# Finer interleaving of attention and expert matmuls on the tensor engine: scores with P·V by head pairs, and the expert down projection split by output half

A Trainium2 kernel in raw Bass, reviewed for correctness before it was run.

## The reference

~~~python
import numpy as np
import jax
import jax.numpy as jnp
def _softmax(x, axis=-1):
    return jax.nn.softmax(x, axis=axis)
def _gelu(x):
    return jax.nn.gelu(x, approximate=True)
def _silu(x):
    return jax.nn.silu(x)
def _sigmoid(x):
    return jax.nn.sigmoid(x)
def _layernorm(x, axis=-1, eps=1e-05):
    m = jnp.mean(x, axis=axis, keepdims=True)
    v = jnp.var(x, axis=axis, keepdims=True)
    return (x - m) / jnp.sqrt(v + eps)
def _scatter_add(tgt, idx, src, axis=0):
    return tgt.at[idx].add(src)
def _segment_sum(src, seg, n):
    return jax.ops.segment_sum(src, seg, n)
kernel_name = 'mk_adaln_d1_jaxref_r4_2e6611'
def setup_inputs(seed: int=0):
    np.random.seed(seed)
    _w = jnp.asarray
    def _L0_attn_setup():
        import jax, jax.numpy as jnp
        import numpy as np
        DIM = 256
        NUM_HEADS = 16
        HD = DIM // NUM_HEADS
        ROPE_DIM = 64
        ROPE_BASE = 10000.0
        def _apply_rope(t):
            D = t.shape[-1]
            N = t.shape[2]
            pos = jnp.arange(N, dtype=t.dtype)
            inv = 1.0 / ROPE_BASE ** (jnp.arange(0, D, 2, dtype=t.dtype) / D)
            freqs = pos[:, None] * inv[None, :]
            cos = jnp.cos(freqs)[None, None]
            sin = jnp.sin(freqs)[None, None]
            e = t[..., 0::2]
            o = t[..., 1::2]
            eo = e * cos - o * sin
            oo = e * sin + o * cos
            return jnp.stack([eo, oo], axis=-1).reshape(t.shape)
        key = jax.random.key(seed)
        ks = jax.random.split(key, 5)
        B, N = (2, 512)
        s = 0.02
        return {'x': jax.random.normal(ks[0], (B, N, DIM), dtype=jnp.float32), 'qkv_w': jax.random.normal(ks[1], (3 * DIM, DIM), dtype=jnp.float32) * s, 'qkv_b': jax.random.normal(ks[2], (3 * DIM,), dtype=jnp.float32) * s, 'proj_w': jax.random.normal(ks[3], (DIM, DIM), dtype=jnp.float32) * s, 'proj_b': jax.random.normal(ks[4], (DIM,), dtype=jnp.float32) * s}
    _L0_attn_in = _L0_attn_setup()
    def _L0_ffn_setup():
        import jax, jax.numpy as jnp
        import numpy as np
        H = 256
        M = 128
        E = 16
        TOP_K = 4
        N_GROUP = 4
        TOPK_GROUP = 2
        SCALE = 2.5
        B, S = (2, 256)
        def _gate(x2d, gate_kernel, gate_bias):
            n = x2d.shape[0]
            logits = jnp.dot(x2d.astype(jnp.float32), gate_kernel.astype(jnp.float32))
            scores = jax.nn.sigmoid(logits)
            scores_for_choice = scores + gate_bias
            group_scores = scores_for_choice.reshape(n, N_GROUP, E // N_GROUP)
            top2 = jax.lax.top_k(group_scores, k=2)[0]
            group_sum = jnp.sum(top2, axis=-1)
            group_idx = jax.lax.top_k(group_sum, k=TOPK_GROUP)[1]
            group_mask = jnp.zeros_like(group_sum).at[jnp.arange(n)[:, None], group_idx].set(1.0)
            score_mask = jnp.repeat(group_mask[:, :, None], E // N_GROUP, axis=2).reshape(n, E)
            masked_scores = jnp.where(score_mask > 0, scores_for_choice, 0.0)
            topk_weight, topk_idx = jax.lax.top_k(masked_scores, k=TOP_K)
            topk_weight = topk_weight / (jnp.sum(topk_weight, axis=-1, keepdims=True) + 1e-20)
            topk_weight = topk_weight * SCALE
            return (topk_idx, topk_weight)
        key = jax.random.key(seed)
        ks = jax.random.split(key, 9)
        sc_h = 1.0 / np.sqrt(H)
        sc_m = 1.0 / np.sqrt(M)
        return {'hidden_states': jax.random.normal(ks[0], (B, S, H), jnp.float32), 'gate_kernel': jax.random.normal(ks[1], (H, E), jnp.float32) * sc_h, 'gate_bias': jax.random.normal(ks[2], (E,), jnp.float32) * 0.01, 'w_gate': jax.random.normal(ks[3], (E, H, M), jnp.float32) * sc_h, 'w_up': jax.random.normal(ks[4], (E, H, M), jnp.float32) * sc_h, 'w_down': jax.random.normal(ks[5], (E, M, H), jnp.float32) * sc_m, 'sw_gate': jax.random.normal(ks[6], (H, 2 * M), jnp.float32) * sc_h, 'sw_up': jax.random.normal(ks[7], (H, 2 * M), jnp.float32) * sc_h, 'sw_down': jax.random.normal(ks[8], (2 * M, H), jnp.float32) * (1.0 / np.sqrt(2 * M))}
    _L0_ffn_in = _L0_ffn_setup()
    _L0_c = _w((lambda *s: np.random.randn(*s).astype(np.float32) * 0.05)(16, 256))
    _L0_wmod = _w((lambda *s: np.random.randn(*s).astype(np.float32) * 0.05)(256, 6 * 256) * 256 ** (-0.5))
    _d = {'L0_attn_x': _L0_attn_in['x'], 'L0_attn_qkv_w': _L0_attn_in['qkv_w'], 'L0_attn_qkv_b': _L0_attn_in['qkv_b'], 'L0_attn_proj_w': _L0_attn_in['proj_w'], 'L0_attn_proj_b': _L0_attn_in['proj_b'], 'L0_ffn_gate_kernel': _L0_ffn_in['gate_kernel'], 'L0_ffn_gate_bias': _L0_ffn_in['gate_bias'], 'L0_ffn_w_gate': _L0_ffn_in['w_gate'], 'L0_ffn_w_up': _L0_ffn_in['w_up'], 'L0_ffn_w_down': _L0_ffn_in['w_down'], 'L0_ffn_sw_gate': _L0_ffn_in['sw_gate'], 'L0_ffn_sw_up': _L0_ffn_in['sw_up'], 'L0_ffn_sw_down': _L0_ffn_in['sw_down'], 'L0_c': _L0_c, 'L0_wmod': _L0_wmod}
    _x0 = _d['L0_attn_x']
    _d['L0_attn_x'] = jax.random.normal(jax.random.fold_in(jax.random.key(seed), 1), (16, 512, 256), dtype=_x0.dtype)
    del _x0
    return _d
def reference(L0_attn_x, L0_attn_qkv_w, L0_attn_qkv_b, L0_attn_proj_w, L0_attn_proj_b, L0_ffn_gate_kernel, L0_ffn_gate_bias, L0_ffn_w_gate, L0_ffn_w_up, L0_ffn_w_down, L0_ffn_sw_gate, L0_ffn_sw_up, L0_ffn_sw_down, L0_c, L0_wmod):
    def _L0_attn_ref(x, qkv_w, qkv_b, proj_w, proj_b):
        import jax, jax.numpy as jnp
        import numpy as np
        DIM = 256
        NUM_HEADS = 16
        HD = DIM // NUM_HEADS
        ROPE_DIM = 64
        ROPE_BASE = 10000.0
        def _apply_rope(t):
            D = t.shape[-1]
            N = t.shape[2]
            pos = jnp.arange(N, dtype=t.dtype)
            inv = 1.0 / ROPE_BASE ** (jnp.arange(0, D, 2, dtype=t.dtype) / D)
            freqs = pos[:, None] * inv[None, :]
            cos = jnp.cos(freqs)[None, None]
            sin = jnp.sin(freqs)[None, None]
            e = t[..., 0::2]
            o = t[..., 1::2]
            eo = e * cos - o * sin
            oo = e * sin + o * cos
            return jnp.stack([eo, oo], axis=-1).reshape(t.shape)
        B, N, C = x.shape
        H, D = (NUM_HEADS, HD)
        scale = D ** (-0.5)
        qkv = x @ qkv_w.T + qkv_b
        qkv = qkv.reshape(B, N, 3, H, D).transpose(2, 0, 3, 1, 4)
        q, k, v = (qkv[0], qkv[1], qkv[2])
        q = jnp.concatenate([_apply_rope(q[..., :ROPE_DIM]), q[..., ROPE_DIM:]], axis=-1)
        k = jnp.concatenate([_apply_rope(k[..., :ROPE_DIM]), k[..., ROPE_DIM:]], axis=-1)
        attn = jnp.einsum('bhnd,bhmd->bhnm', q, k) * scale
        attn = jax.nn.softmax(attn, axis=-1)
        out = jnp.einsum('bhnm,bhmd->bhnd', attn, v)
        out = out.transpose(0, 2, 1, 3).reshape(B, N, C)
        return out @ proj_w.T + proj_b
    def _L0_ffn_ref(hidden_states, gate_kernel, gate_bias, w_gate, w_up, w_down, sw_gate, sw_up, sw_down):
        import jax, jax.numpy as jnp
        import numpy as np
        H = 256
        M = 128
        E = 16
        TOP_K = 4
        N_GROUP = 4
        TOPK_GROUP = 2
        SCALE = 2.5
        B, S = (2, 256)
        def _gate(x2d, gate_kernel, gate_bias):
            n = x2d.shape[0]
            logits = jnp.dot(x2d.astype(jnp.float32), gate_kernel.astype(jnp.float32))
            scores = jax.nn.sigmoid(logits)
            scores_for_choice = scores + gate_bias
            group_scores = scores_for_choice.reshape(n, N_GROUP, E // N_GROUP)
            top2 = jax.lax.top_k(group_scores, k=2)[0]
            group_sum = jnp.sum(top2, axis=-1)
            group_idx = jax.lax.top_k(group_sum, k=TOPK_GROUP)[1]
            group_mask = jnp.zeros_like(group_sum).at[jnp.arange(n)[:, None], group_idx].set(1.0)
            score_mask = jnp.repeat(group_mask[:, :, None], E // N_GROUP, axis=2).reshape(n, E)
            masked_scores = jnp.where(score_mask > 0, scores_for_choice, 0.0)
            topk_weight, topk_idx = jax.lax.top_k(masked_scores, k=TOP_K)
            topk_weight = topk_weight / (jnp.sum(topk_weight, axis=-1, keepdims=True) + 1e-20)
            topk_weight = topk_weight * SCALE
            return (topk_idx, topk_weight)
        orig_shape = hidden_states.shape
        x = hidden_states.reshape(-1, orig_shape[-1])
        topk_idx, topk_weight = _gate(x, gate_kernel, gate_bias)
        onehot = (topk_idx[:, :, None] == jnp.arange(E)[None, None, :]).astype(topk_weight.dtype)
        combine = jnp.einsum('nke,nk->ne', onehot, topk_weight)
        g = jnp.einsum('nh,ehm->enm', x, w_gate)
        u = jnp.einsum('nh,ehm->enm', x, w_up)
        inter = jax.nn.silu(g) * u
        y_e = jnp.einsum('enm,emh->enh', inter, w_down)
        y = jnp.einsum('ne,enh->nh', combine, y_e)
        shared = jnp.dot(jax.nn.silu(jnp.dot(x, sw_gate)) * jnp.dot(x, sw_up), sw_down)
        return (y + shared).reshape(orig_shape)
    x = L0_attn_x
    mod = (_silu(L0_c) @ L0_wmod).reshape(L0_c.shape[0], 6, 1, -1)
    sa, ca, ga, sb, cb, gb = (mod[:, 0], mod[:, 1], mod[:, 2], mod[:, 3], mod[:, 4], mod[:, 5])
    ga = (2 * (ga >= 0) - 1) * jnp.maximum(jnp.abs(ga), 0.25)
    gb = (2 * (gb >= 0) - 1) * jnp.maximum(jnp.abs(gb), 0.25)
    h = _layernorm(x, axis=-1) * (1 + ca) + sa
    x = x + ga * _L0_attn_ref(h, L0_attn_qkv_w, L0_attn_qkv_b, L0_attn_proj_w, L0_attn_proj_b)
    h = _layernorm(x, axis=-1) * (1 + cb) + sb
    x = x + gb * _L0_ffn_ref(h, L0_ffn_gate_kernel, L0_ffn_gate_bias, L0_ffn_w_gate, L0_ffn_w_up, L0_ffn_w_down, L0_ffn_sw_gate, L0_ffn_sw_up, L0_ffn_sw_down)
    return x
_drawn_inputs = setup_inputs
def setup_inputs(seed=0):
    import zlib
    import numpy as np
    out = dict(_drawn_inputs(seed))
    spreads = {}
    factors = {'L0_attn_qkv_w': 8.0,
     'L0_attn_qkv_b': 7.368,
     'L0_attn_proj_w': 6.954,
     'L0_attn_proj_b': 12.203}
    for name, (base, spread) in spreads.items():
        noise = np.random.default_rng([zlib.crc32(name.encode()), seed]).standard_normal(out[name].shape)
        drawn = base * np.exp(spread * noise) if base else spread * noise
        out[name] = jnp.asarray(drawn.astype(out[name].dtype))
    for name, factor in factors.items():
        out[name] = (out[name] * factor).astype(out[name].dtype)
    return out
~~~

## The kernel before

This version passed the check below.

Parts that the change does not touch are left out, as marked.

~~~python
from contextlib import ExitStack
import numpy as np
import concourse.bass as bass
from concourse import mybir
F32 = mybir.dt.float32
F32R = mybir.dt.float32r
BF16 = mybir.dt.bfloat16
ALU = mybir.AluOpType
ACT = mybir.ActivationFunctionType
AX = mybir.AxisListType
P = 128
NB, N, C = 16, 512, 256
H, HD = 16, 16
HALF = HD // 2
E, M = 16, 128
SLOTS = E + 2
TT = N // P
CT = C // P
Q4 = H // 4
LN_EPS = 1e-5
TOPK_EPS = 1e-20
ROUTE_SCALE = 2.5
GATE_MIN = 0.25
SM_SCALE = float(HD) ** -0.5
CONST_DMAS = 11
SENTINEL = -3.0e38
Q_PART = (0, 0, 1, 1, 0, 2)
K_PART = (0, 1, 0, 1, 2, 0)
GROUPS = len(Q_PART)
ROWS = GROUPS * HD
SHIFT_ROWS = 2
SA, CA, GA, GPB, SB, CB, GB = range(0, 14, 2)
MODS = 14
PAIRS = H * TT // 2
RING = PAIRS + 2
TILES = H * TT
GRP = TILES // 4
LN_STEPS = 3 * TT + 1
ROPE_STEPS = 12
PART_STEPS = 8
NORM_STEPS = 4
RT_STEPS = 32
STACK_DMAS = 2 * 2 * GROUPS
SHARED = SLOTS - E
MAX_ITEMS = (0, 5, 5, 4, 4, 4, 4, 4, 4)
EXP_GROUPS = {9: 4, 10: 3, 11: 3, 12: 3, 13: 3}
VW = HD + 1
def build(nc, x, cT, wmod, wqkv, qkb, vb, pw, pb, gk, gb, wffn, cosT, sinT, ident_in, tri_in, out):
    ctx = ExitStack()
    with ctx:
        def sb(name, shape, dt=F32):
            return ctx.enter_context(nc.sbuf_tensor(name, shape, dt))
        def sem(name):
            return ctx.enter_context(nc.semaphore(name))
# ... lines 55 to 90 left out
        in_lo = sb("in_lo", [P, N], F32R)
        mx = sb("mx", [P, TILES])
        m12 = sb("m12", [P, 2, 2, 32], BF16)
        mT = sb("mT", [32, 2, 2, P], BF16)
# ... lines 95 to 99 left out
        cd = nc.dram_tensor("combine_rows", [E, N], F32, kind="Internal").ap()
        S4 = ctx.enter_context(nc.psum_tensor("S4", [P, 4, N], F32))
        S = [S4[:, i, :] for i in range(4)]
        G = ctx.enter_context(nc.psum_tensor("G", [P, N], F32))
        U = ctx.enter_context(nc.psum_tensor("U", [P, N], F32))
        Y = [ctx.enter_context(nc.psum_tensor(f"Y{i}", [P, N], F32)) for i in range(2)]
        O = S[3]
# ... lines 107 to 165 left out
        s_st = sem("s_st")
        s_ex = sem("s_ex")
        s_pv = sem("s_pv")
        s_nm = sem("s_nm")
        s_pj = sem("s_pj")
# ... lines 171 to 181 left out
        s_g, s_u = sem("s_g"), sem("s_u")
        s_fa = sem("s_fa")
        s_fd = sem("s_fd")
        s_fp = sem("s_fp")
        s_dn = sem("s_dn")
        s_ye = sem("s_ye")
        s_yt = sem("s_yt")
# ... lines 189 to 212 left out
        def _(sp):
            def load_cb(f, x):
                if x < 3:
                    last = max(k for k in range(E) if k % 3 == x)
                    if later(f):
                        sp.wait_ge(s_fp, 2 * SLOTS * (f - 1) + 2 * (SHARED + last) + 1)
                else:
                    sp.wait_ge(s_fp, 2 * SLOTS * f + 2 * (SHARED + x - 3) + 1)
                sp.dma_start(cb[:, x % 3, :], cd[x, :].partition_broadcast(P)).then_inc(s_cb[x % 3], 16)
            def shift_rows(b, half):
# ... lines 223 to 274 left out
            def iteration(b, first=False, last=False):
                f = b - 1
                for e in range(SLOTS):
# ... lines 278 to 285 left out
                    elif 3 <= e + 1 < E:
                        load_cb(f, e + 1)
                    if e == 3 and not last:
                        load_x_ln(b, first)
                    if e == rows_slot[1] + 1:
                        load_x_res(b, last)
                    if e == 14 and not last:
                        stack(b + 1, 0)
                    if e == 16 and not last:
                        stack(b + 1, 1)
                if not first:
# ... lines 297 to 321 left out
        def _(pool):
            def combine(f, e):
                pool.wait_ge(s_fd, 2 * SLOTS * f + 2 * e + 1)
                if e < SHARED:
                    pool.nop(nofuse=True)
                    pool.tensor_scalar(ff[:, e % 2, :], ff[:, e % 2, :], 0.5, None,
                                       ALU.mult).then_inc(s_fp, 1)
                else:
                    x = e - SHARED
                    pool.wait_ge(s_cb[x % 3], 16 * cb_uses[x % 3] * f + 16 * (x // 3 + 1))
                    pool.tensor_tensor(ff[:, e % 2, :], ff[:, e % 2, :], cb[:, x % 3, :],
                                       ALU.mult).then_inc(s_fp, 1)
            def in_low(f, e):
                pool.wait_ge(s_fa, 2 * SLOTS * f + 2 * e + 2)
                if e:
                    pool.wait_ge(s_dn, SLOTS * f + e)
                pool.tensor_tensor(in_lo[:, :], ff[:, e % 2, :], in_hi[:, :].bitcast(F32),
                                   ALU.subtract).then_inc(s_fp, 1)
            def remainders(n, t, which):
                for r in range(2):
# ... lines 342 to 373 left out
                    if not last:
                        if e == 14:
                            remainders(b + 1, 0, 1)
                        if e == 15:
                            remainders(b + 1, 1, 0)
                    if e == 15:
                        rstd(b, s_ln2, ve2, rstd2, s_rstd2)
            pool.wait_ge(s_pre, 1)
            rstd(0, s_ln1, ve1, rstd1, s_rstd1)
            for t in range(2):
                remainders(0, t, 0)
                remainders(0, t, 1)
            iteration(0, first=True)
            with pool.Fori(1, NB - 1) as b:
                iteration(b)
            iteration(NB - 1, last=True)
            for e in range(SLOTS):
                combine(NB - 1, e)
                in_low(NB - 1, e)
        @block.scalar
        def _(act):
            def mod(b, k):
                return modB[:, bass.ds(b * MODS + k, 1)]
            def gate_tanh(f, e):
                act.wait_ge(s_g, SLOTS * f + e + 1)
                if e >= 2:
                    act.wait_ge(s_fp, 2 * SLOTS * f + 2 * e - 2)
                act.activation(ff[:, e % 2, :], G[:, :], ACT.Tanh, scale=0.5).then_inc(s_fa, 1)
            def in_high(f, e):
                act.wait_ge(s_fd, 2 * SLOTS * f + 2 * e + 2)
                if e:
                    act.wait_ge(s_dn, SLOTS * f + e)
                act.activation(in_hi[:, :], ff[:, e % 2, :], ACT.Copy).then_inc(s_fa, 1)
            def exp_group(b, g):
                for j in range(4):
                    s = 4 * g + j
                    act.wait_ge(s_st, TILES * b + s + 1)
                    if j == 0 and g >= 2:
                        act.wait_ge(s_pv, GRP * b + g - 1)
                    act.activation(pt[:, g % 2, j, :], S[s % 3], ACT.Exp, scale=SM_SCALE).then_inc(s_ex, 1)
            def h_evac(n, banks, s_ht, s_he, scale, bias):
                for c in range(CT):
                    act.wait_ge(s_ht, 2 * n + 2)
                    act.activation(hf[:, c, :], banks[c], ACT.Identity, scale=mod(n, scale + c),
                                   bias=mod(n, bias + c)).then_inc(s_he, 1)
            def part_copies(n, t, which):
                for r in range(2):
                    if which == 0:
                        act.wait_ge(s_rope, ROPE_STEPS * n + 6 * t + 3 * (r + 1))
                    else:
                        act.wait_ge(s_pp, PART_STEPS * n + 4 * t + r + 1)
                    act.activation(parts[t][:, which, r, :], rope_a[r], ACT.Copy).then_inc(s_pa, 1)
            def proj_evac(b):
                for c in range(CT):
                    act.wait_ge(s_pj, 2 * b + c + 1)
                    act.activation(hf[:, c, :], S[2 + c], ACT.Identity, scale=mod(b, GA + c),
                                   bias=mod(b, GPB + c)).then_inc(s_ae, 1)
            def logits_copy(b):
                act.wait_ge(s_lg, 2 * b + 1)
                act.copy(nrm[0:E, :], S[2][0:E, :]).then_inc(s_la, 1)
            def router_tanh(b):
                act.wait_ge(s_lg, 2 * b + 2)
                if later(b):
                    act.wait_ge(s_rt, RT_STEPS * b)
                act.activation(rv[:, :, :].rearrange("p t e -> p (t e)"), S[3][:, 0:TT * E], ACT.Tanh,
                               scale=0.5).then_inc(s_la, 1)
            def combine_copy(f):
                act.wait_ge(s_ct, f + 1)
                act.copy(nrm[0:E, :], S[0][0:E, :]).then_inc(s_ce, 1)
            def y_evac(f):
                act.wait_ge(s_dn, SLOTS * (f + 1))
                act.wait_ge(s_fp, 2 * SLOTS * (f + 1))
                for c in range(CT):
                    act.activation(ff[:, c, :], Y[c][:, :], ACT.Copy, scale=mod(f, GB + c)).then_inc(s_ye, 1)
            def weights_hi(e):
                act.wait_ge(s_stage[e % 2], 16 * (e // 2 + 1))
                st = stage[e % 2]
                act.activation(wgu_hi[:, e, :, :, :].rearrange("p a c m -> p (a c m)"), st[:, 0:512],
                               ACT.Copy).then_inc(s_whi, 1)
                act.activation(wd_hi[:, e, :], st[:, 512:768], ACT.Copy).then_inc(s_whi, 1)
            def iteration(b, first=False, last=False):
                f = b - 1
                for e in range(SLOTS):
                    if e == 9 and not last:
                        h_evac(b + 1, S[0:2], s_ht1, s_he1, CA, SA)
                    if first:
                        weights_hi(e)
                    else:
                        gate_tanh(f, e)
                        if e == 0:
                            combine_copy(f)
                    gs = groups_of.get(e, [])
                    for g in gs[0:1]:
                        exp_group(b, g)
                    if e == 14 and not last:
                        part_copies(b + 1, 0, 0)
                    if e == 16 and not last:
                        part_copies(b + 1, 1, 1)
                    if e == 17:
                        logits_copy(b)
                    if not first:
                        in_high(f, e)
                    for g in gs[1:]:
                        exp_group(b, g)
                    if e == 14:
                        if not last:
                            part_copies(b + 1, 0, 1)
                        proj_evac(b)
                    if e == 15 and not last:
                        part_copies(b + 1, 1, 0)
                    if e == 16:
                        h_evac(b, S[2:4], s_ht2, s_he2, CB, SB)
                    if e == 17:
                        router_tanh(b)
                if not first:
                    y_evac(f)
            act.wait_ge(s_const, 16 * CONST_DMAS)
            act.activation(c_tanh, c_raw, ACT.Tanh, scale=0.5).then_inc(s_cact, 1)
            act.wait_ge(s_pre, PRE_STEPS)
            h_evac(0, S[0:2], s_ht1, s_he1, CA, SA)
            for t in range(2):
                part_copies(0, t, 0)
                part_copies(0, t, 1)
            iteration(0, first=True)
            with act.Fori(1, NB - 1) as b:
                iteration(b)
            iteration(NB - 1, last=True)
            for e in range(SLOTS):
                gate_tanh(NB - 1, e)
                if e == 0:
                    combine_copy(NB - 1)
                in_high(NB - 1, e)
            y_evac(NB - 1)
        @block.tensor
        def _(pe):
            def split_mm(out_ap, w_hi, w_lo, x_hi, x_lo, first, last):
                pe.matmul(out_ap, w_hi, x_hi, start=first, stop=False)
                pe.matmul(out_ap, w_hi, x_lo, start=False, stop=False)
                return pe.matmul(out_ap, w_lo, upper(x_hi), start=False, stop=last)
            def gate(f, e):
                if e:
                    pe.wait_ge(s_fd, 2 * SLOTS * f + 2 * e - 1)
                else:
                    pe.wait_ge(s_hs2, 4 * f + 4)
                for c in range(CT):
                    mm = split_mm(G[:, :], wgu_hi[:, e, 0, c, :], wgu_lo[:, e, 0, c, :],
                                  h_hi[:, c, :], h_lo[:, c, :], c == 0, c == CT - 1)
                mm.then_inc(s_g, 1)
            def up(f, e):
                if e:
                    pe.wait_ge(s_fd, 2 * SLOTS * f + 2 * e)
                for c in range(CT):
                    mm = split_mm(U[:, :], wgu_hi[:, e, 1, c, :], wgu_lo[:, e, 1, c, :],
                                  h_hi[:, c, :], h_lo[:, c, :], c == 0, c == CT - 1)
                mm.then_inc(s_u, 1)
            def down(f, e):
                pe.wait_ge(s_fa, 2 * SLOTS * f + 2 * e + 2)
                pe.wait_ge(s_fp, 2 * SLOTS * f + 2 * e + 2)
                for c in range(CT):
                    mm = split_mm(Y[c][:, :], wd_hi[:, e, c * P:(c + 1) * P], wd_lo[:, e, c * P:(c + 1) * P],
                                  in_hi[:, :], in_lo[:, :], e == 0, e == SLOTS - 1)
                mm.then_inc(s_dn, 1)
            def max_item(b, item):
                kind, k = item
                i = ring_at[item]
                banks = (S[0], S[1]) if i % 2 == 0 else (S[2], S[3])
                if i >= 2:
                    pe.wait_ge(s_rd, RING * b + i - 1)
                elif i == 0:
                    pe.wait_ge(s_stk, 16 * STACK_DMAS * (b + 1))
                    pe.wait_ge(s_vb, TT * (b + 1))
                    if later(b):
                        pe.wait_ge(s_ce, b)
                if kind == "pair":
                    for j in range(2):
                        h, q = divmod(2 * k + j, TT)
                        mm = pe.matmul(banks[j], qs[0:ROWS, h, q * P:(q + 1) * P], ks[0:ROWS, h, :],
                                       start=True, stop=True)
                    mm.then_inc(s_smx, 1)
                else:
                    pe.wait_ge(s_mm, 4 * b + 2 * k + 2)
                    for part in range(2):
                        mm = pe.transpose(banks[0].bitcast(BF16)[0:32, part * P:(part + 1) * P],
                                          m12[:, k, part, :], ident_b[:, :])
                    mm.then_inc(s_smx, 1)
            def scores(b, g, last):
                quad, kt = divmod(g, TT)
                if g == 0:
                    pe.wait_ge(s_mrow[0], 32 * b + 32)
                    pe.wait_ge(s_rd, RING * (b + 1))
                if quad == 2 and kt == 0:
                    pe.wait_ge(s_mrow[1], 32 * b + 32)
                for j in range(4):
                    s, h = 4 * g + j, 4 * quad + j
                    if s >= 3:
                        pe.wait_ge(s_ex, TILES * b + s - 2)
                    elif s < 2 and not last:
                        pe.wait_ge(s_he1, 2 * b + s + 3)
                    pe.matmul(S[s % 3], ks[0:ROWS + SHIFT_ROWS, h, kt * P:(kt + 1) * P],
                              qs[0:ROWS + SHIFT_ROWS, h, :], start=True, stop=True).then_inc(s_st, 1)
            def times_v(b, g):
                quad, kt = divmod(g, TT)
                pe.wait_ge(s_ex, TILES * b + 4 * g + 4)
                if kt == 0 and quad:
                    pe.wait_ge(s_nm, NORM_STEPS * Q4 * b + NORM_STEPS * (quad - 1) + 1)
                for j in range(4):
                    h = 4 * quad + j
                    mm = pe.matmul(O[32 * j:32 * j + 32, :], v_s[:, kt, h * VW:h * VW + 32], pt[:, g % 2, j, :],
                                   start=(kt == 0), stop=(kt == TT - 1))
                mm.then_inc(s_pv, 1)
            def h_transposes(src, banks, s_ht):
                for c in range(CT):
                    for t in range(TT):
                        mm = pe.transpose(banks[c][:, t * P:(t + 1) * P], src[:, t, c * P:(c + 1) * P], ident[:, :])
                    mm.then_inc(s_ht, 1)
            def qk(n, t):
                if t == 0:
                    pe.wait_ge(s_hs1, 4 * n + 4)
                else:
                    pe.wait_ge(s_rope, ROPE_STEPS * n + 6)
                for r in range(2):
                    col = (2 * t + r) * P
                    for c in range(CT):
                        mm = split_mm(S[r], wqkv_hi[:, c, col:col + P], wqkv_lo[:, c, col:col + P],
                                      h1_hi[:, c, :], h1_lo[:, c, :], c == 0, c == CT - 1)
                    mm.then_inc(s_qk, 1)
            def v_proj(n):
                pe.wait_ge(s_rope, ROPE_STEPS * n + 12)
                for t in range(TT):
                    o = S[t // 2][:, (t % 2) * C:(t % 2 + 1) * C]
                    tok = slice(t * P, (t + 1) * P)
                    for c in range(CT):
                        pe.matmul(o, h1_hi[:, c, tok], wqkv_hi[:, c, 2 * C:], start=(c == 0), stop=False)
                        pe.matmul(o, h1_lo[:, c, tok], wqkv_hi[:, c, 2 * C:], start=False, stop=False)
                        mm = pe.matmul(o, upper(h1_hi[:, c, tok]), wqkv_lo[:, c, 2 * C:],
                                       start=False, stop=(c == CT - 1))
                    if t % 2:
                        mm.then_inc(s_v, 1)
            def projection(b):
                pe.wait_ge(s_nm, NORM_STEPS * Q4 * (b + 1))
                for c in range(CT):
                    for quad in range(Q4):
                        mm = pe.matmul(S[2 + c], pw_s[:, quad, c * P:(c + 1) * P], on[:, quad, :],
                                       start=(quad == 0), stop=(quad == Q4 - 1))
                    mm.then_inc(s_pj, 1)
            def back_transposes(src, s_t):
                for t in range(TT):
                    for c in range(CT):
                        o = (t % 2) * C + c * P
                        mm = pe.transpose(S[2 + t // 2][:, o:o + P], src[:, c, t * P:(t + 1) * P], ident[:, :])
                    if t % 2:
                        mm.then_inc(s_t, 1)
            def logits(b):
                pe.wait_ge(s_he2, 2 * b + 2)
                for c in range(CT):
                    mm = pe.matmul(S[2][0:E, :], gk_s[:, c, :], hf[:, c, :], start=(c == 0), stop=(c == CT - 1))
                mm.then_inc(s_lg, 1)
            def logit_transposes(b):
                pe.wait_ge(s_la, 2 * b + 1)
                pe.nop(nofuse=True)
                for t in range(TT):
                    mm = pe.transpose(S[3][:, t * E:(t + 1) * E], nrm[0:E, t * P:(t + 1) * P], ident[0:E, 0:E])
                mm.then_inc(s_lg, 1)
            def combine_transposes(f):
                pe.wait_ge(s_rt, RT_STEPS * (f + 1))
                for t in range(TT):
                    mm = pe.transpose(S[0][0:E, t * P:(t + 1) * P], comb[:, t, :], ident[:, :])
                mm.then_inc(s_ct, 1)
            def iteration(b, first=False, last=False):
                f = b - 1
                for e in range(SLOTS):
                    items = ring_of.get(e, [])
                    gs = groups_of.get(e, [])
                    if not first:
                        gate(f, e)
                    for item in items[0:2]:
                        max_item(b, item)
                    for g in gs[0:1]:
                        scores(b, g, last)
                        if g:
                            times_v(b, g - 1)
                    if e == 14:
                        times_v(b, GRP - 1)
                        if not last:
                            qk(b + 1, 0)
                    if e == 15 and not last:
                        qk(b + 1, 1)
                    if e == 16 and not last:
                        v_proj(b + 1)
                    if not first:
                        up(f, e)
                        if e == 0:
                            pe.wait_ge(s_vb, TT * (b + 1))
                            combine_transposes(f)
                        if e == 17:
                            logits(b)
                        if e:
                            down(f, e - 1)
                    elif e == 17:
                        logits(b)
                    for item in items[2:]:
                        max_item(b, item)
                    for g in gs[1:]:
                        scores(b, g, last)
                        times_v(b, g - 1)
                    if e == rows_slot[1] and not last:
                        pe.wait_ge(s_ln1, LN_STEPS * (b + 2))
                        pe.wait_ge(s_rd, RING * b + RING - 1)
                        h_transposes(xa, S[0:2], s_ht1)
                    if e == 14:
                        projection(b)
                    if e == 15:
                        pe.wait_ge(s_ae, 2 * b + 2)
                        back_transposes(hf, s_at)
                    if e == 16:
                        pe.wait_ge(s_ln2, LN_STEPS * (b + 1))
                        h_transposes(hft, S[2:4], s_ht2)
                    if e == 17:
                        logit_transposes(b)
                if not first:
                    down(f, SLOTS - 1)
                    y_back(f, 2 * b + 2)
            def y_back(f, router_reads):
                pe.wait_ge(s_la, router_reads)
                pe.wait_ge(s_ye, 2 * f + 2)
                back_transposes(ff, s_yt)
            pe.wait_ge(s_wmod, 16)
            pe.wait_ge(s_pre, SILU_STEPS)
            for k in range(6 * CT):
                for c in range(CT):
                    mm = pe.matmul(S[2][:, k * NB:(k + 1) * NB], wmod_v[:, c, k * P:(k + 1) * P],
                                   c_silu[:, c * NB:(c + 1) * NB], start=(c == 0), stop=(c == CT - 1))
            mm.then_inc(s_modp, 1)
            pe.wait_ge(s_ln1, LN_STEPS)
            h_transposes(xa, S[0:2], s_ht1)
            pe.wait_ge(s_pre, PRE_STEPS)
            qk(0, 0)
            qk(0, 1)
            v_proj(0)
            iteration(0, first=True)
            with pe.Fori(1, NB - 1) as b:
                iteration(b)
            iteration(NB - 1, last=True)
            f = NB - 1
            for e in range(SLOTS):
                gate(f, e)
                up(f, e)
                if e == 0:
                    combine_transposes(f)
                else:
                    down(f, e - 1)
            down(f, SLOTS - 1)
            y_back(f, 2 * NB)
        @block.vector
        def _(dve):
            def gated(f, e):
                dve.wait_ge(s_fa, 2 * SLOTS * f + 2 * e + 1)
                dve.scalar_tensor_tensor(ff[:, e % 2, :], ff[:, e % 2, :], 1.0, G[:, :], ALU.add,
                                         ALU.mult).then_inc(s_fd, 1)
            def times_up(f, e):
                dve.wait_ge(s_u, SLOTS * f + e + 1)
                dve.wait_ge(s_fp, 2 * SLOTS * f + 2 * e + 1)
                dve.tensor_tensor(ff[:, e % 2, :], ff[:, e % 2, :], U[:, :], ALU.mult).then_inc(s_fd, 1)
            def max_item(b, item):
                kind, k = item
                i = ring_at[item]
                lo = 0 if i % 2 == 0 else 2
                dve.wait_ge(s_smx, RING * b + i + 1)
                if kind == "rows":
                    src = S[lo].bitcast(BF16)[0:32, 0:2 * P]
                    dve.tensor_copy(mT[:, k, :, :].rearrange("r a q -> r (a q)"), src).then_inc(s_rd, 1)
                    return
                dve.tensor_reduce(mx[:, 2 * k:2 * k + 2], S4[:, lo:lo + 2, :], AX.X, ALU.max,
                                  negate=True).then_inc(s_rd, 1)
                if k in (PAIRS // 2 - 1, PAIRS - 1):
                    half = k // (PAIRS // 2)
                    m = mx[:, 32 * half:32 * half + 32]
                    dve.wait_ge(s_rd, RING * b + i + 1)
                    dve.tensor_copy(m12[:, half, 0, :], m).then_inc(s_mm, 1)
                    dve.wait_ge(s_mm, 4 * b + 2 * half + 1)
                    dve.tensor_tensor(m12[:, half, 1, :], m, m12[:, half, 0, :], ALU.subtract).then_inc(s_mm, 1)
            def norm(b, quad):
                k = NORM_STEPS * Q4 * b + NORM_STEPS * quad
                dve.wait_ge(s_pv, GRP * b + 4 * quad + 4)
                if quad:
                    dve.wait_ge(s_nm, k)
                elif later(b):
                    dve.wait_ge(s_cdw, 16 * b)
                else:
                    dve.wait_ge(s_rope, ROPE_STEPS)
                dve.transpose(nrm[:, :], O).then_inc(s_nm, 1)
                by_token = nrm[:, :].rearrange("p (k d) -> p k d", d=32)
                dve.wait_ge(s_nm, k + 1)
                dve.reciprocal(rec[:, :], by_token[:, :, HD]).then_inc(s_nm, 1)
                dve.wait_ge(s_nm, k + 2)
                dve.tensor_tensor(by_token, by_token, rec[:, :].unsqueeze(2).broadcast_to([P, N // 32, 32]),
                                  ALU.mult).then_inc(s_nm, 1)
                dve.wait_ge(s_nm, k + 3)
                dve.transpose(on[:, quad, :], nrm[:, :]).then_inc(s_nm, 1)
            def ln_stats(n, st, mv, ve, s_ln):
                for t in range(TT):
                    dve.bn_stats(st[:, t, :], xa[:, t, :]).then_inc(s_ln, 1)
                for t in range(TT):
                    dve.wait_ge(s_ln, LN_STEPS * n + TT)
                    dve.nop(nofuse=True)
                    dve.bn_aggr(mv[:, t, :], st[:, t, :]).then_inc(s_ln, 1)
                dve.wait_ge(s_ln, LN_STEPS * n + 2 * TT)
                dve.tensor_scalar(ve[:, :], mv[:, :, 1], LN_EPS, None, ALU.add).then_inc(s_ln, 1)
            def ln_rows(n, dst, mv, r, s_ln, s_r):
                dve.wait_ge(s_r, n + 1)
                for t in range(TT):
                    dve.tensor_scalar(dst[:, t, :], xa[:, t, :], mv[:, t, 0:1], r[:, t:t + 1],
                                      ALU.subtract, ALU.mult).then_inc(s_ln, 1)
            def split_h(n, hi, lo, s_he, s_hs):
                for c in range(CT):
                    dve.wait_ge(s_he, 2 * n + c + 1)
                    dve.tensor_copy(hi[:, c, :], hf[:, c, :]).then_inc(s_hs, 1)
                for c in range(CT):
                    dve.wait_ge(s_hs, 4 * n + c + 1)
                    dve.tensor_tensor(lo[:, c, :], hf[:, c, :], hi[:, c, :].bitcast(F32),
                                      ALU.subtract).then_inc(s_hs, 1)
            def rope(n, t):
                b0, b1 = qkb_s[:, 2 * t:2 * t + 1], qkb_s[:, 2 * t + 1:2 * t + 2]
                k = 6 * t
                for r in range(2):
                    c0, c1, op = ((cos_s, sin_s, ALU.subtract), (sin_s, cos_s, ALU.add))[r]
                    dve.wait_ge(s_qk, 4 * n + 2 * t + 1)
                    if t:
                        dve.wait_ge(s_pp, PART_STEPS * n + 3 + r)
                    dve.scalar_tensor_tensor(rope_a[r], S[0], b0, c0[:, :], ALU.add,
                                             ALU.mult).then_inc(s_rope, 1)
                    dve.wait_ge(s_qk, 4 * n + 2 * t + 2)
                    if k:
                        dve.wait_ge(s_rope, ROPE_STEPS * n + k)
                    elif later(n):
                        dve.wait_ge(s_nm, NORM_STEPS * Q4 * n)
                    dve.scalar_tensor_tensor(rope_b, S[1], b1, c1[:, :], ALU.add,
                                             ALU.mult).then_inc(s_rope, 1)
                    dve.wait_ge(s_rope, ROPE_STEPS * n + k + 2)
                    dve.tensor_tensor(rope_a[r], rope_a[r], rope_b, op).then_inc(s_rope, 1)
                    k += 3
            def v_bias(n):
                for t in range(TT):
                    dve.wait_ge(s_v, 2 * n + t // 2 + 1)
                    dve.tensor_tensor(v_heads[t][:, :, 0:HD],
                                      S[t // 2][:, (t % 2) * C:(t % 2 + 1) * C].rearrange("p (h d) -> p h d", h=H),
                                      vb_s[:, :].rearrange("p (h d) -> p h d", h=H), ALU.add).then_inc(s_vb, 1)
            def add_y(f):
                x2f = x2[:, :, :].rearrange("p t c -> p (t c)")
                dve.wait_ge(s_x2, 16 * f + 16)
                for i in range(2):
                    dve.wait_ge(s_yt, 2 * f + i + 1)
                    dve.tensor_tensor(x2f[:, i * N:(i + 1) * N], S[2 + i], x2f[:, i * N:(i + 1) * N],
                                      ALU.add).then_inc(s_ya, 1)
            def residual(b):
                xaf = xa[:, :, :].rearrange("p t c -> p (t c)")
                dve.wait_ge(s_xres, 16 * b + 16)
                for i in range(2):
                    dve.wait_ge(s_at, 2 * b + i + 1)
                    dve.tensor_tensor(xaf[:, i * N:(i + 1) * N], S[2 + i], xaf[:, i * N:(i + 1) * N],
                                      ALU.add).then_inc(s_rs, 1)
            def router(b):
# ... lines 836 to 849 left out
                step(dve.tensor_tensor(q2, v4[:, :, 0:2], v4[:, :, 2:4], ALU.min))
                top, mid, low, gs, rank = (rs_[:, i, :] for i in range(5))
                step(dve.tensor_tensor(top, p2[:, :, 0], p2[:, :, 1], ALU.max))
                step(dve.tensor_tensor(mid, p2[:, :, 0], p2[:, :, 1], ALU.min))
                step(dve.tensor_tensor(low, q2[:, :, 0], q2[:, :, 1], ALU.max))
                step(dve.tensor_tensor(mid, mid, low, ALU.max))
                step(dve.tensor_tensor(gs, top, mid, ALU.add))
                gs3 = gs.rearrange("p (t g) -> p t g", g=4)
                other = gs3.unsqueeze(2).broadcast_to([P, TT, 4, 4])
                own = gs3.unsqueeze(3).broadcast_to([P, TT, 4, 4])
# ... lines 860 to 887 left out
            def iteration(b, first=False, last=False):
                f = b - 1
                for e in range(SLOTS):
                    items = ring_of.get(e, [])
                    gs = groups_of.get(e, [])
                    early = [g // 4 - 1 for g in gs[0:1] if g and g % 4 == 0]
                    late = [g // 4 - 1 for g in gs[1:] if g % 4 == 0]
                    if not first:
                        gated(f, e)
                    for item in items[0:2]:
                        max_item(b, item)
                    if e == 9 and not last:
                        split_h(b + 1, h1_hi, h1_lo, s_he1, s_hs1)
                    for quad in early:
                        norm(b, quad)
                    if e == 14:
                        norm(b, Q4 - 1)
# ... lines 905 to 912 left out
                    for item in items[2:]:
                        max_item(b, item)
                    for quad in late:
                        norm(b, quad)
                    if not last:
                        if e == 6:
# ... lines 919 to 984 left out
SILU_STEPS = 7
PRE_STEPS = SILU_STEPS + 2 + 6 + 10 + 1
def layouts(a):
# ... lines 988 to 998 left out
    gu = np.stack([gate, up], 1).reshape(SLOTS, 2, CT, P, M).transpose(0, 3, 1, 2, 4).reshape(SLOTS, P, 4 * M)
    down = np.concatenate([a["L0_ffn_sw_down"].reshape(2, M, C), a["L0_ffn_w_down"]])
    inv = f32(1.0) / f32(10000.0) ** (np.arange(0, HD, 2, dtype=f32) / f32(HD))
    freqs = np.arange(N, dtype=f32)[None, :] * np.repeat(inv, H)[:, None]
    tri = (np.arange(4)[None, :] < np.arange(4)[:, None]).astype(f32).reshape(16)
    return {
        "x": a["L0_attn_x"], "cT": a["L0_c"].T, "wmod": a["L0_wmod"], "wqkv": wqkv, "qkb": qkb,
        "vb": a["L0_attn_qkv_b"][2 * C:], "pw": pw.reshape(P, Q4, C),
        "pb": a["L0_attn_proj_b"].reshape(CT, P).T, "gk": a["L0_ffn_gate_kernel"],
        "gb": a["L0_ffn_gate_bias"], "wffn": np.concatenate([gu, down], axis=2),
        "cosT": np.cos(freqs), "sinT": np.sin(freqs), "ident_in": np.eye(P, dtype=f32), "tri_in": tri,
    }
def kernel(**inputs):
# ... lines 1012 to 1015 left out
    args = {k: nc.dram_tensor(k, v.shape, F32, kind="ExternalInput").ap() for k, v in arrays.items()}
    out = nc.dram_tensor("out", (NB, N, C), F32, kind="ExternalOutput").ap()
# ... lines 1018 to 1021 left out
~~~

## The change

The change keeps the tensor engine supplied while ScalarE works through the exponentials. P·V of the previous group is issued in head pairs between the score matmuls of the current group, and each head waits only for its own exponential. The down projection of the previous expert is cut into its two output banks, which are placed between score groups so that their matmuls fill the time the score banks take to drain. Buffers, semaphores and the work of the other engines stay as they were.

~~~diff
--- before.py
+++ after.py
@@ -525,15 +525,17 @@
                 for c in range(CT):
                     mm = split_mm(U[:, :], wgu_hi[:, e, 1, c, :], wgu_lo[:, e, 1, c, :],
                                   h_hi[:, c, :], h_lo[:, c, :], c == 0, c == CT - 1)
                 mm.then_inc(s_u, 1)
-            def down(f, e):
-                pe.wait_ge(s_fa, 2 * SLOTS * f + 2 * e + 2)
-                pe.wait_ge(s_fp, 2 * SLOTS * f + 2 * e + 2)
-                for c in range(CT):
+            def down(f, e, halves=range(CT)):
+                for c in halves:
+                    if c == 0:
+                        pe.wait_ge(s_fa, 2 * SLOTS * f + 2 * e + 2)
+                        pe.wait_ge(s_fp, 2 * SLOTS * f + 2 * e + 2)
                     mm = split_mm(Y[c][:, :], wd_hi[:, e, c * P:(c + 1) * P], wd_lo[:, e, c * P:(c + 1) * P],
                                   in_hi[:, :], in_lo[:, :], e == 0, e == SLOTS - 1)
-                mm.then_inc(s_dn, 1)
+                    if c == CT - 1:
+                        mm.then_inc(s_dn, 1)
             def max_item(b, item):
                 kind, k = item
                 i = ring_at[item]
                 banks = (S[0], S[1]) if i % 2 == 0 else (S[2], S[3])
@@ -555,9 +557,9 @@
                     for part in range(2):
                         mm = pe.transpose(banks[0].bitcast(BF16)[0:32, part * P:(part + 1) * P],
                                           m12[:, k, part, :], ident_b[:, :])
                     mm.then_inc(s_smx, 1)
-            def scores(b, g, last):
+            def scores_times_v(b, g, last):
                 quad, kt = divmod(g, TT)
                 if g == 0:
                     pe.wait_ge(s_mrow[0], 32 * b + 32)
                     pe.wait_ge(s_rd, RING * (b + 1))
@@ -570,18 +572,21 @@
                     elif s < 2 and not last:
                         pe.wait_ge(s_he1, 2 * b + s + 3)
                     pe.matmul(S[s % 3], ks[0:ROWS + SHIFT_ROWS, h, kt * P:(kt + 1) * P],
                               qs[0:ROWS + SHIFT_ROWS, h, :], start=True, stop=True).then_inc(s_st, 1)
-            def times_v(b, g):
+                    if g and j % 2:
+                        times_v(b, g - 1, range(j - 1, j + 1))
+            def times_v(b, g, heads=range(4)):
                 quad, kt = divmod(g, TT)
-                pe.wait_ge(s_ex, TILES * b + 4 * g + 4)
-                if kt == 0 and quad:
+                if kt == 0 and quad and 0 in heads:
                     pe.wait_ge(s_nm, NORM_STEPS * Q4 * b + NORM_STEPS * (quad - 1) + 1)
-                for j in range(4):
+                for j in heads:
                     h = 4 * quad + j
+                    pe.wait_ge(s_ex, TILES * b + 4 * g + j + 1)
                     mm = pe.matmul(O[32 * j:32 * j + 32, :], v_s[:, kt, h * VW:h * VW + 32], pt[:, g % 2, j, :],
                                    start=(kt == 0), stop=(kt == TT - 1))
-                mm.then_inc(s_pv, 1)
+                if 3 in heads:
+                    mm.then_inc(s_pv, 1)
             def h_transposes(src, banks, s_ht):
                 for c in range(CT):
                     for t in range(TT):
                         mm = pe.transpose(banks[c][:, t * P:(t + 1) * P], src[:, t, c * P:(c + 1) * P], ident[:, :])
@@ -648,11 +653,9 @@
                         gate(f, e)
                     for item in items[0:2]:
                         max_item(b, item)
                     for g in gs[0:1]:
-                        scores(b, g, last)
-                        if g:
-                            times_v(b, g - 1)
+                        scores_times_v(b, g, last)
                     if e == 14:
                         times_v(b, GRP - 1)
                         if not last:
                             qk(b + 1, 0)
@@ -666,17 +669,22 @@
                             pe.wait_ge(s_vb, TT * (b + 1))
                             combine_transposes(f)
                         if e == 17:
                             logits(b)
-                        if e:
-                            down(f, e - 1)
                     elif e == 17:
                         logits(b)
+                    for g in gs[1:2]:
+                        scores_times_v(b, g, last)
+                    if e and not first:
+                        down(f, e - 1, range(CT)[0:1])
+                    for g in gs[2:3]:
+                        scores_times_v(b, g, last)
+                    if e and not first:
+                        down(f, e - 1, range(CT)[1:])
                     for item in items[2:]:
                         max_item(b, item)
-                    for g in gs[1:]:
-                        scores(b, g, last)
-                        times_v(b, g - 1)
+                    for g in gs[3:]:
+                        scores_times_v(b, g, last)
                     if e == rows_slot[1] and not last:
                         pe.wait_ge(s_ln1, LN_STEPS * (b + 2))
                         pe.wait_ge(s_rd, RING * b + RING - 1)
                         h_transposes(xa, S[0:2], s_ht1)
~~~

## The check

The check is the build for the chip, then a run in the instruction-level simulator with its race detector on. The run must end, and the outputs must be finite and agree with the reference within bounds. The ways it can end:

A. it passes
B. a data race: two accesses to the same memory (SBUF, PSUM or DRAM) that nothing orders, a PSUM bank conflict among them
C. a semaphore race: a wait that different increments can meet, or an increment or clear that is not ordered with a wait and can change what the wait sees
D. deadlock or hang: instructions wait on each other for ever, whether the build finds the cycle, the simulator stops, or the run times out
E. NaN or inf turns up in an output or on the way
F. wrong values: finite, but they differ from the reference by more than the check allows
G. a read of memory that was never written or still holds another tile's data, or an access out of bounds
H. the build refuses the kernel: no space, an operand or instruction that the hardware rules do not allow, or a check of the builder such as low-precision accumulation
I. the chip stops the program with an error

## The review, before the run

**Order of PE against ACT in slots 9 to 13 (highest risk).** Only the PE program moved, so its new order has to be compared with the unchanged ACT order.

`EXP_GROUPS` gives slot 9 groups 0 to 3. ACT in slot 9 runs `gate_tanh(f, e)`, `exp_group` for `gs[0:1]`, `in_high(f, e)`, then `exp_group` for `gs[1:]`. `in_high` holds `act.wait_ge(s_dn, SLOTS * f + e)`, because `in_hi` is one buffer and `down(f, e - 1)` must finish reading it.

PE in slot 9 now runs `gate`, group 0, `up`, group 1 (`gs[1:2]`), down half 0, group 2, down half 1, group 3. `s_dn` is incremented only under `if c == CT - 1`, after groups 1 and 2. Previously the whole of `down(f, e - 1)` preceded `gs[1:]`.

Numbers for b = 1, f = 0, e = 9:
- After group 0, ACT has finished exponentials 0 to 3 of this batch, so `s_ex` = 64 + 4 = 68.
- PE reached `s_dn` = 8 with `down(0, 7)` in slot 8. ACT's `in_high(0, 9)` needs 9.
- Group 1 on PE has s = 4 to 7, with `pe.wait_ge(s_ex, TILES * b + s - 2)`. The waits are 66, 67, 68 and 69. The first three pass, and so do the P·V waits for group 0 (65 to 68).
- s = 7 needs 69, which is exponential 4. That is the first activation of `exp_group(b, 1)`, which ACT issues after `in_high(0, 9)`.
- `in_high` needs `down(0, 8)`, both halves of which PE issues after s = 7.

PE waits for ACT and ACT waits for PE. There are three rotating banks (`S[s % 3]`), so a four-tile group cannot be issued without an exponential from that same group. No other engine breaks the cycle. Pool's `in_low(0, 9)` itself waits for `in_high`, and DVE increments neither `s_dn` nor `s_ex`.

Iteration 0 escapes, because `first=True` has neither `in_high` nor `down`. The cycle closes on the first trip of the `Fori` loop.

**P·V and the probability buffer.** `times_v` waits `TILES * b + 4 * g + j + 1`, exactly the exponential that wrote `pt[:, g % 2, j, :]`. ACT rewrites that half only after `s_pv` ≥ `GRP * b + g - 1`. The increment sits on head 3, the last matmul of the group in PE order. Safe.

**Bank O.** Each head writes its own 32-partition quadrant, so the interleaved accumulation groups do not clear each other's written bits. The PSUM page of the Trainium skill gives bank × quadrant as the zero region. The wait on `norm`'s first transpose is kept for `0 in heads`, and heads 2 and 3 follow it in PE order. `s_pv` still rises once per group, 16 per batch. Safe.

**Score banks.** The guards for s ≥ 3 and the `s_he1` guards for s < 2 are unchanged. Safe against overwrite.

**Down halves.** Half 0 carries the `s_fa` and `s_fp` waits, and half 1 follows it on the same engine. `Y[0]` and `Y[1]` are separate banks, and the start and stop flags are unchanged. `s_dn` rises once per expert, 18 per batch. Counts are right; only the placement hurts.

**Slots without score groups.** The slices of `gs` are empty, so both halves run together as before. Ring items occupy slots 1 to 8 and do not mix with groups.

**Indices and numerics.** `range(CT)[0:1]` and `[1:]` cover both banks. No dtype, shape or arithmetic changes, and there is no new uninitialised read.

The place that deserves the least trust is `for g in gs[1:2]: scores_times_v(b, g, last)` ahead of `down(f, e - 1, ...)`, against ACT's `in_high` ahead of `gs[1:]`.

Chances: A 3%, B 1%, C 1%, D 93%, E 0.3%, F 0.7%, G 0.3%, H 0.5%, I 0.2%.

Forecast: D

## The result

The version deadlocked.

~~~text
DeadlockException: Deadlock detected!
simulate(): machine quiescent with 17 timeline(s) still parked — deadlock:
  core 0 I-1491: parked on SemWait { wait: SyncWait { sync_type: semaphore, id: 157, ant_name: Some("s_dn"), wait_mode: sem_ge_reg, wait_value: None, wait_reg: Some("Activation_tmp_1420") }, receive_overhead_ns: 8 }
  core 0 I-1493: parked on DeviceAcquire { device: Engine { engine: Activation, component: WAIT_STAGE }, role: OTHER, parts: DeviceParts { mask: 65535, mode: 0 } }
  core 0 I-256: parked on SemWait { wait: SyncWait { sync_type: semaphore, id: 156, ant_name: Some("s_fp"), wait_mode: sem_ge_reg, wait_value: None, wait_reg: Some("SP_tmp_253") }, receive_overhead_ns: 0 }
  core 0 I-3416: parked on DeviceAcquire { device: Engine { engine: PE, component: WAIT_STAGE }, role: OTHER, parts: DeviceParts { mask: 65535, mode: 0 } }
  core 0 I-3416: parked on SemWait { wait: SyncWait { sync_type: semaphore, id: 136, ant_name: Some("s_ex"), wait_mode: sem_ge_reg, wait_value: None, wait_reg: Some("PE_tmp_3413") }, receive_overhead_ns: 29 }
  core 0 I-3418: parked on DeviceAcquire { device: Engine { engine: PE, component: WAIT_STAGE }, role: OTHER, parts: DeviceParts { mask: 65535, mode: 0 } }
  core 0 I-3420: parked on DeviceAcquire { device: Engine { engine: PE, component: WAIT_STAGE }, role: OTHER, parts: DeviceParts { mask: 65535, mode: 0 } }
  core 0 I-3422: parked on DeviceAcquire { device: Engine { engine: PE, component: WAIT_STAGE }, role: OTHER, parts: DeviceParts { mask: 65535, mode: 0 } }
  core 0 I-6107: parked on SemWait { wait: SyncWait { sync_type: semaphore, id: 154, ant_name: Some("s_fa"), wait_mode: sem_ge_reg, wait_value: None, wait_reg: Some("DVE_tmp_6104") }, receive_overhead_ns: 7 }
  core 0 I-6109: parked on DeviceAcquire { device: Engine { engine: DVE, component: WAIT_STAGE }, role: OTHER, parts: DeviceParts { mask: 65535, mode: 0 } }
  core 0 I-710: parked on SemWait { wait: SyncWait { sync_type: semaphore, id: 154, ant_name: Some("s_fa"), wait_mode: sem_ge_reg, wait_value: None, wait_reg: Some("Pool_tmp_706") }, receive_overhead_ns: 8 }
  Core 0: ACT waits for PE, PE waits for ACT.
  The program has branches, so an instruction said to be still to come may never run.
  Core 0: ACT is stuck at I-1491 (Activation, kernel.py:406): s_dn (Sem157) is 8 and must be >= 9. PE I-2987 (Matmult, kernel.py:512) adds 1 on each pass of its loop, and PE is stuck in that loop at I-3416; 53 more instructions would add to it.
[cut]
~~~

## The repair

A later version passed the same check. Against the failing version:

~~~diff
--- before.py
+++ after.py
@@ -457,29 +457,29 @@
                     if e == 9 and not last:
                         h_evac(b + 1, S[0:2], s_ht1, s_he1, CA, SA)
                     if first:
                         weights_hi(e)
                     else:
                         gate_tanh(f, e)
                         if e == 0:
                             combine_copy(f)
                     gs = groups_of.get(e, [])
-                    for g in gs[0:1]:
+                    for g in gs[0:3]:
                         exp_group(b, g)
                     if e == 14 and not last:
                         part_copies(b + 1, 0, 0)
                     if e == 16 and not last:
                         part_copies(b + 1, 1, 1)
                     if e == 17:
                         logits_copy(b)
                     if not first:
                         in_high(f, e)
-                    for g in gs[1:]:
+                    for g in gs[3:]:
                         exp_group(b, g)
                     if e == 14:
                         if not last:
                             part_copies(b + 1, 0, 1)
                         proj_evac(b)
                     if e == 15 and not last:
                         part_copies(b + 1, 1, 0)
                     if e == 16:
                         h_evac(b, S[2:4], s_ht2, s_he2, CB, SB)
~~~

## Which parts matter

Each of these was run through the same check:

- only the part of the repair at lines 466 to 466 (from `for g in gs[0:1]:`) of the failing version: failed with a data race ("PsumBankConflict: PSUM bank conflict (core 0): Activation READ(S4) and the earlier PE WRITE(S4) both use PSUM bank 0, partitions 0-31, and nothing orders them: the earlier instruction is PE instruction #177 and engine Activation is only synchronized with PE instructions through #174. Two engines may not access one 2048-byte PSUM bank within the same 32-partition quadrant at the same time, reads included and whether or not their bytes overlap (here partitions 0-127 on PE and 0-127 on Activation): the bank is one single-ported RAM per partition and the har")
- only the part of the repair at lines 476 to 476 (from `for g in gs[1:]:`) of the failing version: deadlocked, as before

## Why

The fault is a change of order on PE that ACT's order does not match. In slot 9 of a batch with an FFN behind it (`first` false), PE runs in code order:

1. `gate(f, 9)`
2. score group 0
3. `up(f, 9)`
4. score group 1, from `for g in gs[1:2]:`
5. `down(f, e - 1, range(CT)[0:1])`
6. score group 2
7. `down(f, e - 1, range(CT)[1:])`, where `mm.then_inc(s_dn, 1)` sits under `if c == CT - 1`
8. score group 3

ACT runs `gate_tanh(f, 9)`, `exp_group` for group 0, `in_high(f, 9)`, then `exp_group` for groups 1 to 3. `in_high` holds `act.wait_ge(s_dn, SLOTS * f + e)`.

The message says s_dn "is 8 and must be >= 9". With `SLOTS` = 18, the value 9 means f = 0 and e = 9, so b = 1, the first trip of the `Fori` loop. The 8 increments are `down(0, 0)` to `down(0, 7)`.

By then ACT has finished group 0 of batch 1, so `s_ex` is 64 + 4 = 68. Group 1 on PE is s = 4 to 7, with waits `TILES * b + s - 2` of 66, 67, 68 and 69. The value 69 needs the first exponential of group 1.

ACT's holder, `exp_group` for group 1, stands after `in_high(0, 9)`, where ACT waits. PE's holder, the second half of `down(0, 8)`, stands after s = 7, where PE waits. So PE waits for ACT on `s_ex` and ACT waits for PE on `s_dn`. The tool's "ACT waits for PE, PE waits for ACT" names the same pair.

The waits on `s_fa` in DVE and Pool follow from this, since only ACT raises `s_fa` and its next increment is `in_high`. The SP wait on `s_fp` depends on Pool in turn.

Before the change all of `down(f, e - 1)` preceded `gs[1:]` on PE, which matched ACT. Batch 0 escapes because with `first=True` it has neither `in_high` nor `down`.

The repair moves groups 1 and 2 ahead of `in_high` on ACT (`gs[0:3]`) and leaves `gs[3:]` behind it. That is where PE places them around the second down half. ACT can now supply `s_ex` for groups 1 and 2 without `s_dn`. The `s_pv` wait of group 2 is met by the P·V of group 0, issued within group 1 on PE. PE then reaches the `s_dn` increment and `in_high` proceeds. Slots 10 to 13 have three groups each, so there `gs[3:]` is empty. This cures the cycle; no wait was weakened.

The two lines split one list, so neither works alone.

- **Only line 466.** Groups 1 and 2 run twice. The second pass meets `s_st` waits that are already satisfied, so nothing orders its reads after later score writes. The numbers fit batch 0. Counting only matmuls and transposes, with the second `h_transposes` before slot 9, 156 PE instructions precede group 0. Then #174 is s = 11 and #177 is s = 12, written to `S[0]`. The repeated s = 6 reads that bank. The tool does not state its numbering, so this is a fit, not a proof. If it holds, this run stopped before the place of the deadlock.
- **Only line 476.** ACT skips groups 1 and 2, so nothing supplies the exponentials PE needs. By the code this would already stop batch 0. The run shows only that it deadlocked, not where.

The per-head `s_ex` waits in `times_v`, the `s_pv` placement and the bank split of `down` stay unchanged in the passing version, so they pass the check once ACT's order fits. That alone does not clear them, since PE's new order is unchanged there too; but the cycle above needs only group 1 placed ahead of the `s_dn` increment. Putting both down halves back before `gs[1:2]` on PE should also break the cycle (not run).

## On a chip

A chip would hang too: both waits are real semaphore waits in in-order streams, and no other engine raises `s_dn` or `s_ex`. The Trainium skill's "Debugging Trainium Hangs" page lists unsatisfiable semaphore waits as a cause of hangs, and its "TensorE: Matmul & The Clock Gate" page says only LDWEIGHTS is pulled ahead while matmuls stay in program order, so PE could not escape. No chip run is shown.

## The review in hindsight

The review was right in letter and place, and in its numbers but for the detail below. The deciding step was to set the new PE order beside the ACT code that had not changed, and to work out one concrete batch: "s = 7 needs 69, which is exponential 4", against `s_ex` = 68 and `s_dn` = 8. The tool reported the same `s_dn` values, 8 and 9, and a PE wait on `s_ex`.

It also gave the general reason. With three rotating score banks, a four-tile group always needs an exponential from that same group. It explained as well why batch 0 gets through.

One detail is imprecise: "so do the P·V waits for group 0 (65 to 68)". Heads 2 and 3 are issued after the matmul of s = 7, so the waits on 67 and 68 are never reached. Only 65 and 66 are passed. The conclusion does not depend on it.

## What to carry to other kernels

When work is reordered on one engine, list the new order beside the unchanged order of each engine it exchanges semaphores with, and check that every increment still comes before the wait that, through the other engine, depends on it. Correct totals per trip do not help if the increment has moved behind such a wait. Where few buffers rotate under a larger group, find the first item that needs a result from its own group, because everything placed after it depends on the other engine's progress. When a repair splits one list between two places, both slices must change together: here one alone raced and the other alone deadlocked.
